# Last state of the selective scan: products with C moved to the Vector engine in column halves, with the state sum and its evacuation split to match

A Trainium2 kernel in raw Bass, reviewed for correctness before it was run.

## The reference

~~~python
import numpy as np
import jax
import jax.numpy as jnp
def _softmax(x, axis=-1):
    return jax.nn.softmax(x, axis=axis)
def _gelu(x):
    return jax.nn.gelu(x, approximate=True)
def _silu(x):
    return jax.nn.silu(x)
def _sigmoid(x):
    return jax.nn.sigmoid(x)
def _layernorm(x, axis=-1, eps=1e-05):
    m = jnp.mean(x, axis=axis, keepdims=True)
    v = jnp.var(x, axis=axis, keepdims=True)
    return (x - m) / jnp.sqrt(v + eps)
def _scatter_add(tgt, idx, src, axis=0):
    return tgt.at[idx].add(src)
def _segment_sum(src, seg, n):
    return jax.ops.segment_sum(src, seg, n)
kernel_name = 'mk_recurrent_d2_jaxref_r8_4e01af'
def setup_inputs(seed: int=0):
    np.random.seed(seed)
    _w = jnp.asarray
    def _L0_attn_setup():
        import jax, jax.numpy as jnp
        import numpy as np
        from jax import lax
        D_MODEL, D_STATE, D_CONV, EXPAND = (128, 16, 4, 2)
        D_INNER = D_MODEL * EXPAND
        LN_EPS = 1e-05
        def _silu(v):
            return v * jax.nn.sigmoid(v)
        def _forward(x, W_in, conv_w, conv_b, W_x, W_dt, b_dt, A_log, D_param, W_out, ln_g, ln_b):
            B, T, _ = x.shape
            xz = jnp.einsum('btd,ed->bte', x, W_in)
            xp, z = (xz[..., :D_INNER], xz[..., D_INNER:])
            xc = lax.conv_general_dilated(jnp.transpose(xp, (0, 2, 1)), conv_w, window_strides=(1,), padding=[(D_CONV - 1, 0)], feature_group_count=D_INNER, dimension_numbers=('NCH', 'OIH', 'NCH')) + conv_b[None, :, None]
            xc = _silu(jnp.transpose(xc, (0, 2, 1)))
            ssm = jnp.einsum('bti,si->bts', xc, W_x)
            Bp, Cp = (ssm[..., :D_STATE], ssm[..., D_STATE:])
            dt = jax.nn.softplus(jnp.einsum('bti,oi->bto', xc, W_dt) + b_dt)
            A = -jnp.exp(A_log)
            def step(h, inp):
                x_t, b_t, c_t, dt_t = inp
                dA = jnp.exp(dt_t[..., None] * A)
                h = dA * h + dt_t[..., None] * b_t[:, None, :] * x_t[..., None]
                y_t = jnp.einsum('bds,bs->bd', h, c_t)
                return (h, y_t)
            h0 = jnp.zeros((B, D_INNER, D_STATE), dtype=x.dtype)
            tm = lambda a: jnp.moveaxis(a, 1, 0)
            _, ys = lax.scan(step, h0, (tm(xc), tm(Bp), tm(Cp), tm(dt)))
            y = jnp.moveaxis(ys, 0, 1)
            mu = jnp.mean(y, axis=-1, keepdims=True)
            var = jnp.mean((y - mu) ** 2, axis=-1, keepdims=True)
            y = (y - mu) * lax.rsqrt(var + LN_EPS) * ln_g + ln_b
            y = y + xc * D_param
            y = y * _silu(z)
            return jnp.einsum('bti,di->btd', y, W_out)
        key = jax.random.key(seed)
        ks = jax.random.split(key, 12)
        B, T = (4, 256)
        x = jax.random.normal(ks[0], (B, T, D_MODEL), dtype=jnp.float32)
        W_in = jax.random.normal(ks[1], (2 * D_INNER, D_MODEL), dtype=jnp.float32) * D_MODEL ** (-0.5)
        conv_w = jax.random.normal(ks[2], (D_INNER, 1, D_CONV), dtype=jnp.float32) * D_CONV ** (-0.5)
        conv_b = jax.random.normal(ks[3], (D_INNER,), dtype=jnp.float32) * 0.01
        W_x = jax.random.normal(ks[4], (2 * D_STATE, D_INNER), dtype=jnp.float32) * D_INNER ** (-0.5)
        dt_init_std = D_INNER ** (-0.5)
        W_dt = jax.random.uniform(ks[5], (D_INNER, D_INNER), minval=-dt_init_std, maxval=dt_init_std, dtype=jnp.float32)
        dt = jnp.exp(jax.random.uniform(ks[6], (D_INNER,)) * (np.log(0.1) - np.log(0.001)) + np.log(0.001))
        b_dt = dt + jnp.log(-jnp.expm1(-dt))
        A_log = jnp.log(jnp.arange(1, D_STATE + 1, dtype=jnp.float32) * 0.5)
        D_param = jnp.ones((D_INNER,), dtype=jnp.float32)
        W_out = jax.random.normal(ks[7], (D_MODEL, D_INNER), dtype=jnp.float32) * D_MODEL ** (-0.5)
        ln_g = jnp.ones((D_INNER,), dtype=jnp.float32)
        ln_b = jnp.zeros((D_INNER,), dtype=jnp.float32)
        return {'x': x, 'W_in': W_in, 'conv_w': conv_w, 'conv_b': conv_b, 'W_x': W_x, 'W_dt': W_dt, 'b_dt': b_dt, 'A_log': A_log, 'D_param': D_param, 'W_out': W_out, 'ln_g': ln_g, 'ln_b': ln_b}
    _L0_attn_in = _L0_attn_setup()
    def _L0_ffn_setup():
        import jax, jax.numpy as jnp
        import numpy as np
        H = 128
        E = 8
        B, S = (4, 256)
        key = jax.random.key(seed)
        k1, k2, k3, k4 = jax.random.split(key, 4)
        x = jax.random.normal(k1, (B, S, H), dtype=jnp.float32)
        wg = jax.random.normal(k2, (H, E), dtype=jnp.float32) * 0.02
        W = jax.random.normal(k3, (E, H, H), dtype=jnp.float32) * 0.02
        b = jax.random.normal(k4, (E, H), dtype=jnp.float32) * 0.02
        return {'x': x, 'wg': wg, 'W': W, 'b': b}
    _L0_ffn_in = _L0_ffn_setup()
    def _L1_attn_setup():
        import jax, jax.numpy as jnp
        import numpy as np
        B, T, D, H = (4, 256, 128, 16)
        HD = D // H
        ROPE_BASE = 10000.0
        def rotate_half(x):
            x1 = x[..., ::2]
            x2 = x[..., 1::2]
            return jnp.stack((-x2, x1), axis=-1).reshape(x.shape)
        def rope_tables(seq_len, dim, dtype=jnp.float32):
            inv = 1.0 / ROPE_BASE ** (jnp.arange(0, dim, 2, dtype=jnp.float32) / dim)
            t = jnp.arange(seq_len, dtype=jnp.float32)
            freqs = jnp.einsum('i,j->ij', t, inv)
            emb = jnp.concatenate((freqs, freqs), axis=-1)
            return (jnp.cos(emb).astype(dtype)[None, None], jnp.sin(emb).astype(dtype)[None, None])
        key = jax.random.key(seed)
        ks = jax.random.split(key, 9)
        s = 0.02
        return {'x': jax.random.normal(ks[0], (B, T, D), jnp.float32), 'Wq': jax.random.normal(ks[1], (D, D), jnp.float32) * s, 'bq': jnp.zeros((D,), jnp.float32), 'Wk': jax.random.normal(ks[2], (D, D), jnp.float32) * s, 'bk': jnp.zeros((D,), jnp.float32), 'Wv': jax.random.normal(ks[3], (D, D), jnp.float32) * s, 'bv': jnp.zeros((D,), jnp.float32), 'Wo': jax.random.normal(ks[4], (D, D), jnp.float32) * s, 'bo': jnp.zeros((D,), jnp.float32)}
    _L1_attn_in = _L1_attn_setup()
    def _L1_ffn_setup():
        import jax, jax.numpy as jnp
        import numpy as np
        N, T, D = (4, 512, 128)
        NUM_EXPERTS = 8
        EXPERT_CAP = 2.0
        MLP_RATIO = 4
        HIDDEN = MLP_RATIO * D
        key = jax.random.key(seed)
        k1, k2, k3, k4 = jax.random.split(key, 4)
        x = jax.random.normal(k1, (N, T, D), dtype=jnp.float32)
        gate_w = jax.random.truncated_normal(k2, -2.0, 2.0, (D, NUM_EXPERTS), dtype=jnp.float32) * 0.02
        w1 = jax.random.normal(k3, (NUM_EXPERTS, D, HIDDEN), dtype=jnp.float32) * 0.02
        w2 = jax.random.normal(k4, (NUM_EXPERTS, HIDDEN, D), dtype=jnp.float32) * 0.02
        return {'x': x, 'gate_w': gate_w, 'w1': w1, 'w2': w2}
    _L1_ffn_in = _L1_ffn_setup()
    _d = {'L0_attn_x': _L0_attn_in['x'], 'L0_attn_W_in': _L0_attn_in['W_in'], 'L0_attn_conv_w': _L0_attn_in['conv_w'], 'L0_attn_conv_b': _L0_attn_in['conv_b'], 'L0_attn_W_x': _L0_attn_in['W_x'], 'L0_attn_W_dt': _L0_attn_in['W_dt'], 'L0_attn_b_dt': _L0_attn_in['b_dt'], 'L0_attn_A_log': _L0_attn_in['A_log'], 'L0_attn_D_param': _L0_attn_in['D_param'], 'L0_attn_W_out': _L0_attn_in['W_out'], 'L0_attn_ln_g': _L0_attn_in['ln_g'], 'L0_attn_ln_b': _L0_attn_in['ln_b'], 'L0_ffn_wg': _L0_ffn_in['wg'], 'L0_ffn_W': _L0_ffn_in['W'], 'L0_ffn_b': _L0_ffn_in['b'], 'L1_attn_Wq': _L1_attn_in['Wq'], 'L1_attn_bq': _L1_attn_in['bq'], 'L1_attn_Wk': _L1_attn_in['Wk'], 'L1_attn_bk': _L1_attn_in['bk'], 'L1_attn_Wv': _L1_attn_in['Wv'], 'L1_attn_bv': _L1_attn_in['bv'], 'L1_attn_Wo': _L1_attn_in['Wo'], 'L1_attn_bo': _L1_attn_in['bo'], 'L1_ffn_gate_w': _L1_ffn_in['gate_w'], 'L1_ffn_w1': _L1_ffn_in['w1'], 'L1_ffn_w2': _L1_ffn_in['w2']}
    _x0 = _d['L0_attn_x']
    _d['L0_attn_x'] = jax.random.normal(jax.random.fold_in(jax.random.key(seed), 1), (4, 1024, 128), dtype=_x0.dtype)
    del _x0
    return _d
def reference(L0_attn_x, L0_attn_W_in, L0_attn_conv_w, L0_attn_conv_b, L0_attn_W_x, L0_attn_W_dt, L0_attn_b_dt, L0_attn_A_log, L0_attn_D_param, L0_attn_W_out, L0_attn_ln_g, L0_attn_ln_b, L0_ffn_wg, L0_ffn_W, L0_ffn_b, L1_attn_Wq, L1_attn_bq, L1_attn_Wk, L1_attn_bk, L1_attn_Wv, L1_attn_bv, L1_attn_Wo, L1_attn_bo, L1_ffn_gate_w, L1_ffn_w1, L1_ffn_w2):
    def _L0_attn_ref(x, W_in, conv_w, conv_b, W_x, W_dt, b_dt, A_log, D_param, W_out, ln_g, ln_b):
        import jax, jax.numpy as jnp
        import numpy as np
        from jax import lax
        D_MODEL, D_STATE, D_CONV, EXPAND = (128, 16, 4, 2)
        D_INNER = D_MODEL * EXPAND
        LN_EPS = 1e-05
        def _silu(v):
            return v * jax.nn.sigmoid(v)
        def _forward(x, W_in, conv_w, conv_b, W_x, W_dt, b_dt, A_log, D_param, W_out, ln_g, ln_b):
            B, T, _ = x.shape
            xz = jnp.einsum('btd,ed->bte', x, W_in)
            xp, z = (xz[..., :D_INNER], xz[..., D_INNER:])
            xc = lax.conv_general_dilated(jnp.transpose(xp, (0, 2, 1)), conv_w, window_strides=(1,), padding=[(D_CONV - 1, 0)], feature_group_count=D_INNER, dimension_numbers=('NCH', 'OIH', 'NCH')) + conv_b[None, :, None]
            xc = _silu(jnp.transpose(xc, (0, 2, 1)))
            ssm = jnp.einsum('bti,si->bts', xc, W_x)
            Bp, Cp = (ssm[..., :D_STATE], ssm[..., D_STATE:])
            dt = jax.nn.softplus(jnp.einsum('bti,oi->bto', xc, W_dt) + b_dt)
            A = -jnp.exp(A_log)
            def step(h, inp):
                x_t, b_t, c_t, dt_t = inp
                dA = jnp.exp(dt_t[..., None] * A)
                h = dA * h + dt_t[..., None] * b_t[:, None, :] * x_t[..., None]
                y_t = jnp.einsum('bds,bs->bd', h, c_t)
                return (h, y_t)
            h0 = jnp.zeros((B, D_INNER, D_STATE), dtype=x.dtype)
            tm = lambda a: jnp.moveaxis(a, 1, 0)
            _, ys = lax.scan(step, h0, (tm(xc), tm(Bp), tm(Cp), tm(dt)))
            y = jnp.moveaxis(ys, 0, 1)
            mu = jnp.mean(y, axis=-1, keepdims=True)
            var = jnp.mean((y - mu) ** 2, axis=-1, keepdims=True)
            y = (y - mu) * lax.rsqrt(var + LN_EPS) * ln_g + ln_b
            y = y + xc * D_param
            y = y * _silu(z)
            return jnp.einsum('bti,di->btd', y, W_out)
        return _forward(x, W_in, conv_w, conv_b, W_x, W_dt, b_dt, A_log, D_param, W_out, ln_g, ln_b)
    def _L0_ffn_ref(x, wg, W, b):
        import jax, jax.numpy as jnp
        import numpy as np
        H = 128
        E = 8
        B, S = (4, 256)
        Bb, Ss, Hh = x.shape
        Ee = wg.shape[1]
        T = Bb * Ss
        C = T // Ee
        xt = x.reshape(T, Hh)
        logits = xt @ wg
        probs = jax.nn.softmax(logits, axis=-1)
        idx = jnp.argmax(probs, axis=-1)
        mask = jax.nn.one_hot(idx, Ee, dtype=xt.dtype)
        locations = jnp.cumsum(mask, axis=0) - mask
        mask = mask * (locations < C).astype(xt.dtype)
        gate = jnp.sum(probs * mask, axis=-1)
        loc_s = jnp.sum(locations * mask, axis=-1).astype(jnp.int32)
        loc_oh = jax.nn.one_hot(loc_s, C, dtype=xt.dtype)
        dispatch = mask[:, :, None] * loc_oh[:, None, :]
        combine = gate[:, None, None] * dispatch
        exp_in = jnp.einsum('tec,th->ech', dispatch, xt)
        exp_out = jnp.einsum('ech,efh->ecf', exp_in, W) + b[:, None, :]
        out = jnp.einsum('tec,ecf->tf', combine, exp_out)
        return out.reshape(Bb, Ss, Hh)
    def _L1_attn_ref(x, Wq, bq, Wk, bk, Wv, bv, Wo, bo):
        import jax, jax.numpy as jnp
        import numpy as np
        B, T, D, H = (4, 256, 128, 16)
        HD = D // H
        ROPE_BASE = 10000.0
        def rotate_half(x):
            x1 = x[..., ::2]
            x2 = x[..., 1::2]
            return jnp.stack((-x2, x1), axis=-1).reshape(x.shape)
        def rope_tables(seq_len, dim, dtype=jnp.float32):
            inv = 1.0 / ROPE_BASE ** (jnp.arange(0, dim, 2, dtype=jnp.float32) / dim)
            t = jnp.arange(seq_len, dtype=jnp.float32)
            freqs = jnp.einsum('i,j->ij', t, inv)
            emb = jnp.concatenate((freqs, freqs), axis=-1)
            return (jnp.cos(emb).astype(dtype)[None, None], jnp.sin(emb).astype(dtype)[None, None])
        b, t, d = x.shape
        def proj(W, bias):
            return (x @ W.T + bias).reshape(b, t, H, HD).transpose(0, 2, 1, 3)
        q, k, v = (proj(Wq, bq), proj(Wk, bk), proj(Wv, bv))
        cos, sin = rope_tables(t, HD, x.dtype)
        q = q * cos + rotate_half(q) * sin
        k = k * cos + rotate_half(k) * sin
        scale = 1.0 / jnp.sqrt(jnp.asarray(HD, x.dtype))
        attn = jnp.einsum('bhqd,bhkd->bhqk', q, k) * scale
        attn = jax.nn.softmax(attn, axis=-1)
        out = jnp.einsum('bhqk,bhkd->bhqd', attn, v)
        out = out.transpose(0, 2, 1, 3).reshape(b, t, d)
        return out @ Wo.T + bo
    def _L1_ffn_ref(x, gate_w, w1, w2):
        import jax, jax.numpy as jnp
        import numpy as np
        N, T, D = (4, 512, 128)
        NUM_EXPERTS = 8
        EXPERT_CAP = 2.0
        MLP_RATIO = 4
        HIDDEN = MLP_RATIO * D
        x = x.astype(jnp.float32)
        n, t, d = x.shape
        k = int(EXPERT_CAP * t / NUM_EXPERTS)
        scores = jnp.einsum('ntd,de->nte', x, gate_w)
        probs = jax.nn.softmax(scores, axis=-1)
        probs = jnp.transpose(probs, (0, 2, 1))
        g, m = jax.lax.top_k(probs, k)
        xin = jax.vmap(lambda xb, mb: xb[mb])(x, m)
        h = jax.nn.gelu(jnp.einsum('nekd,edf->nekf', xin, w1))
        h = jnp.einsum('nekf,efd->nekd', h, w2)
        weighted = g[..., None] * h
        flat_idx = (m + jnp.arange(n, dtype=m.dtype)[:, None, None] * t).reshape(-1)
        out = jnp.zeros((n * t, d), dtype=jnp.float32).at[flat_idx].add(weighted.reshape(-1, d))
        out = out.reshape(n, t, d)
        return out.astype(jnp.bfloat16)
    x = L0_attn_x
    xn = _layernorm(x, axis=-1)
    s = _L0_attn_ref(xn, L0_attn_W_in, L0_attn_conv_w, L0_attn_conv_b, L0_attn_W_x, L0_attn_W_dt, L0_attn_b_dt, L0_attn_A_log, L0_attn_D_param, L0_attn_W_out, L0_attn_ln_g, L0_attn_ln_b)
    g = _silu(_L0_ffn_ref(xn, L0_ffn_wg, L0_ffn_W, L0_ffn_b))
    x = x + s * g
    xn = _layernorm(x, axis=-1)
    s = _L1_attn_ref(xn, L1_attn_Wq, L1_attn_bq, L1_attn_Wk, L1_attn_bk, L1_attn_Wv, L1_attn_bv, L1_attn_Wo, L1_attn_bo)
    g = _silu(_L1_ffn_ref(xn, L1_ffn_gate_w, L1_ffn_w1, L1_ffn_w2))
    x = x + s * g
    return x
_drawn_inputs = setup_inputs
def setup_inputs(seed=0):
    import zlib
    import numpy as np
    out = dict(_drawn_inputs(seed))
    spreads = {'L0_attn_D_param': (1.0, 0.6),
     'L0_attn_ln_g': (1.0, 0.6),
     'L0_attn_ln_b': (0.0, 0.8),
     'L1_attn_bq': (0.0, 0.8),
     'L1_attn_bk': (0.0, 0.8),
     'L1_attn_bv': (0.0, 0.8),
     'L1_attn_bo': (0.0, 0.8)}
    factors = {'L0_attn_W_in': 2.709,
     'L0_attn_conv_w': 2.673,
     'L0_attn_conv_b': 8.0,
     'L0_attn_W_x': 3.276,
     'L0_attn_W_dt': 8.0,
     'L0_attn_b_dt': 4.968,
     'L0_attn_A_log': 5.168,
     'L0_ffn_wg': 2.812,
     'L0_ffn_b': 8.0,
     'L1_attn_Wq': 8.0,
     'L1_attn_Wk': 8.0,
     'L1_attn_Wv': 8.0,
     'L1_attn_Wo': 8.0,
     'L1_ffn_gate_w': 8.0,
     'L1_ffn_w1': 8.0,
     'L1_ffn_w2': 8.0}
    for name, (base, spread) in spreads.items():
        noise = np.random.default_rng([zlib.crc32(name.encode()), seed]).standard_normal(out[name].shape)
        drawn = base * np.exp(spread * noise) if base else spread * noise
        out[name] = jnp.asarray(drawn.astype(out[name].dtype))
    for name, factor in factors.items():
        out[name] = (out[name] * factor).astype(out[name].dtype)
    return out
~~~

## The kernel before

This version passed the check below.

Parts that the change does not touch are left out, as marked.

~~~python
from contextlib import ExitStack
import numpy as np
import concourse.bass as bass
from concourse import mybir
F32 = mybir.dt.float32
BF16 = mybir.dt.bfloat16
I32 = mybir.dt.int32
ALU = mybir.AluOpType
ACT = mybir.ActivationFunctionType
AX_X = mybir.AxisListType.X
P = 128
B, T, D = 4, 1024, 128
NBLK = T // P
HALF = T // 2
DI, NH2 = 256, 2
NS = 16
TAPS = 4
E = 8
CAP0 = B * T // E
K1 = 2 * T // E
H, HD = 16, 8
HG = 4
HID = 512
EPS = 1e-5
PARTS = 96
LOWEST = float(np.finfo(np.float32).min)
ONE_BITS = 29
def mixed_layers(nc, t, out):
    with ExitStack() as ctx:
        def sb(name, shape, dt=F32, stack=ctx):
            return stack.enter_context(nc.sbuf_tensor(name, shape, dt))
        def sem(name):
            return ctx.enter_context(nc.semaphore(name))
        ps = ctx.enter_context(nc.psum_tensor("ps", [P, 8, HALF], F32))
        def banks(b, n, parts=P):
            return ps[0:parts, b:b + n, :].rearrange("p b c -> p (b c)")
        def over(ap, axis, n):
            v = ap.unsqueeze(axis)
            shape = list(v.shape)
# ... lines 40 to 152 left out
        parts_dram = nc.dram_tensor("parts_dram", (2, 3, P, T), BF16, kind="Internal").ap()
        top_dram = nc.dram_tensor("top_dram", (3, H * NBLK, P), BF16, kind="Internal").ap()
# ... lines 155 to 167 left out
        N_LOADS = 16 * len(loads)
# ... lines 169 to 174 left out
        TOP_AHEAD = 4
        HALF_AHEAD = 2
        HID_AHEAD = 16
        DVE_PART = 5 * T // 8
        EXP_AHEAD = 5
        TILE = (0, 1, 2, 0, 1, 2, 0, 1)
        LAG = (2, 2, 5, 3, 3, 3, 3, 3)
# ... lines 182 to 184 left out
        def alone(engine):
            engine.sem_inc(S("passed"), 1)
        cols = [slice(c * HALF, (c + 1) * HALF) for c in range(2)]
        block = ctx.enter_context(nc.Block())
        @block.sync
        def _(sp):
# ... lines 191 to 197 left out
            def store_parts(b, i):
                sp.wait_ge(S("qk_parts_ready"), 2 * b + i + 1)
                sp.dma_start(parts_dram[i].rearrange("j p t -> p j t"), qk_parts[i]).then_inc(S(f"parts_stored{i}"), 16)
            sp.sem_inc(S(f"ops_loaded{H // 2}"), 1)
            def first_weights(b):
                for e in range(2):
# ... lines 204 to 206 left out
            def sequence(b, more):
# ... lines 208 to 221 left out
                load_ops(k_op, 1, H // 2)
                with sp.Fori(1, E // 2) as e2:
                    for i in range(2):
                        e = e2 * 2 + i
                        sp.wait_ge(S("hid_used"), 8 * (b * E + e) - 8 + HID_AHEAD)
                        sp.dma_start(w1[i][:], t["w1"][e]).then_inc(S(f"expert_loaded{i}"), 16)
                        sp.dma_start(w2[i][:], t["w2"][e].rearrange("(m p) d -> p m d", p=P)).then_inc(S(f"expert_loaded{i}"), 16)
                sp.wait_ge(S("top_parts_ready"), b + 1)
                sp.dma_start(top_dram.rearrange("j r q -> r j q"), top_parts[:]).then_inc(S("top_stored"), 16)
                sp.wait_ge(S("top_stored"), 16 * b + 16)
                sp.dma_start(q_op[72:75], top_dram.rearrange("j (h k) q -> j h (k q)", h=H)).then_inc(S("top_loaded"), 16)
                if more:
                    first_weights(b + 1)
                sp.wait_ge(S("out_ready"), b + 2)
                sp.dma_start(out[b].rearrange("(k p) d -> p k d", p=P), x_all[:, b]).then_inc(S("stored"), 16)
            first_weights(0)
            with sp.Fori(0, B - 1) as b:
                sequence(b, True)
            sequence(B - 1, False)
            sp.wait_ge(S("stored"), 16 * B)
        @block.gpsimd
        def _(pool):
            pool.wait_ge(S("w_loaded"), N_LOADS)
            for k in range(TAPS):
                i = nc.gpsimd.tensor_tensor(w_tap[:, k, :], w_in[:, 0:DI], tap_b[:, k, :], ALU.mult)
            i.then_inc(S("taps_ready"), 1)
            pool.sem_inc(S("hc_ready"), 2)
            def times_c(i, n):
                pool.wait_ge(S("scanned"), n + 3)
                pool.wait_ge(S("c_ready"), n + 2)
                pool.wait_ge(S("summed"), n + 1)
                nc.gpsimd.tensor_tensor(hc[i][:, 0, DVE_PART:], hs[i][:, 0, DVE_PART:], c_sb[i][:, DVE_PART:], ALU.mult)
                nc.gpsimd.tensor_tensor(hc[i][:, 1], hs[i][:, 1], c_sb[i][:], ALU.mult).then_inc(S("hc_ready"), 1)
            with pool.Fori(0, B) as b:
                for n, h in enumerate((1, 0)):
                    pool.wait_ge(S("u1_ready"), 2 * b + n + 1)
                    nc.gpsimd.tensor_tensor(hc[0][:, h], hs[1][:, h], dA[0][:, h], ALU.subtract).then_inc(S("lost_ready"), 1)
                with pool.Fori(0, NS // 2) as s2:
                    for i in range(2):
                        times_c(i, b * NS + s2 * 2 + i)
            with pool.Fori(0, B) as b:
                pool.wait_ge(S("acc_zero"), b + 1)
                alone(pool)
                with pool.Fori(0, E) as e:
                    for c in range(2):
                        n = (b * E + e) * 2 + c
                        pool.wait_ge(S("weighted_ready"), n + 2)
                        pool.wait_ge(S("acc_done"), n + 2)
                        nc.gpsimd.tensor_tensor(acc[:, cols[c]], acc[:, cols[c]], weighted, ALU.add).then_inc(S("acc_done"), 1)
        @block.scalar
        def _(act):
            A = nc.scalar.activation
            act.wait_ge(S("w_loaded"), N_LOADS)
            A(a_exp[:], a_log[:], ACT.Exp).then_inc(S("a_exp_ready"), 1)
            act.sem_inc(S("c_ready"), 1)
            act.wait_ge(S("setup"), 1)
            def norms(n):
                act.wait_ge(S("var_ready"), n + 1)
                A(std[:], mv[:, :, 1], ACT.Sqrt, bias=eps_col[:]).then_inc(S("std_ready"), 1)
                for b in range(B):
                    act.wait_ge(S("xnT_ps"), n * B + b + 1)
                    A(xnT_all[:, b, TAPS - 1:], banks(2 * (b % 3), 2), ACT.Copy).then_inc(S("xnT_ready"), 1)
                act.wait_ge(S("lg_ready"), n + 1)
                A(ex[:], lg[:], ACT.Exp).then_inc(S("ex_ready"), 1)
            def decay(i, s, n):
                act.wait_ge(S("scanned"), n + 1)
                act.wait_ge(S("dt_seen"), 1)
                A(dA[i][:, :, 1:], dt_[:, :, 1:], ACT.Exp, scale=a_neg[:, bass.ds(s, 1)]).then_inc(S("decay_ready"), 1)
            def keep_c(i, n):
                act.wait_ge(S("c_ps"), n + 1)
                act.wait_ge(S("hc_ready"), n + 1)
                act.wait_ge(S("c_used"), n + 1)
                A(c_sb[i][:], banks(2, 2), ACT.Copy).then_inc(S("c_ready"), 1)
            def front(b):
                act.wait_ge(S("conv_ps"), 2 * b + 1)
# ... lines 297 to 304 left out
                A(mid[64:96, :], rest[64:96, :], ACT.Copy).then_inc(S("part2"), 1)
            def middle(b):
                for n, h in enumerate((1, 0)):
                    act.wait_ge(S("dt_ps"), 2 * b + 2)
                    if h == 0:
                        act.wait_ge(S("relu_ready"), 2 * b + 1)
                    A(dt_[:, h, :], banks(2 + 2 * h, 2), ACT.Abs, bias=b_dt[:, h:h + 1]).then_inc(S("abs_ready"), 1)
                for n, h in enumerate((1, 0)):
                    act.wait_ge(S("abs_ready"), 2 * b + n + 1)
                    A(dA[0][:, h], dt_[:, h], ACT.Exp, scale=-1.0).then_inc(S("u_ready"), 1)
                for n, h in enumerate((1, 0)):
                    act.wait_ge(S("u_ready"), 2 * b + n + 1)
                    A(dA[1][:, h], dA[0][:, h], ACT.Ln, bias=1.0).then_inc(S("ln_ready"), 1)
                act.wait_ge(S("bc_ps"), b + 1)
                A(bc[:], banks(0, 2, PARTS), ACT.Copy).then_inc(S("part1"), 1)
                for h in range(NH2):
                    i = A(skip[:, h, :], xc[:, h, :], ACT.Identity, scale=d_par[:, h:h + 1], bias=ln_b[:, h:h + 1])
                i.then_inc(S("skip_ready"), 1)
                act.wait_ge(S("rest_ready"), 2 * b + 2)
                A(bc[32:64, :], rest[32:64, :], ACT.Copy)
                A(mid[64:96, :], rest[64:96, :], ACT.Copy).then_inc(S("part2"), 1)
                act.wait_ge(S("dt_ready"), 2 * b + 2)
                for i in range(2):
                    decay(i, i, b * NS + i)
                act.wait_ge(S("ffn_done"), b * E + E + 2)
                A(s_gT[:], banks(6, 2), ACT.Silu).then_inc(S("s_g_ready"), 1)
                for i in range(2):
                    keep_c(i, b * NS + i)
                with act.Fori(1, NS // 2) as s2:
                    for i in range(2):
                        decay(i, s2 * 2 + i, b * NS + s2 * 2 + i)
                        keep_c(i, b * NS + s2 * 2 + i)
            def tail(b):
                act.wait_ge(S("summed"), b * NS + NS + 2)
                for c in range(2):
                    A(hs[0][:, :, cols[c]], y_ps(c), ACT.Copy).then_inc(S("y_ready"), 1)
                for c in range(2):
                    act.wait_ge(S("yc_ready"), 2 * b + c + 1)
                    A(dA[0][:, :, cols[c]], hs[1][:, :, cols[c]], ACT.Square).then_inc(S("sq_ready"), 1)
                for c in range(2):
                    act.wait_ge(S("yvar_ps"), 2 * b + c + 1)
                    A(c_sb[0][:, cols[c]], ps[:, 2 + c, :], ACT.Ln, bias=eps_col[:]).then_inc(S("lnvar"), 1)
                for c in range(2):
                    act.wait_ge(S("lnvar"), 2 * b + c + 1)
                    A(c_sb[1][:, cols[c]], c_sb[0][:, cols[c]], ACT.Exp, scale=-0.5).then_inc(S("yrstd_ready"), 1)
                for c in range(2):
                    act.wait_ge(S("z_ps"), 2 * b + c + 1)
                    A(zs[:, :, cols[c]], y_ps(c), ACT.Silu).then_inc(S("zs_ready"), 1)
            norms(0)
            front(0)
            with act.Fori(0, B - 1) as b:
                middle(b)
                tail(b)
                front(b + 1)
            middle(B - 1)
            tail(B - 1)
            norms(1)
            act.sem_inc(S("s_half"), HALF_AHEAD)
            act.sem_inc(S("hid_ready"), 2)
            act.sem_inc(S("gate_sb_ready"), 1)
            act.wait_ge(S("w1_loaded"), N_LOADS1)
            def first_gates(b):
                act.wait_ge(S("gpadT_ps"), b + 1)
                A(gparts1[:], banks(4, 2, PARTS), ACT.Copy).then_inc(S("gpart1"), 1)
            def second_gates(b):
                act.wait_ge(S("grest_ready"), b + 1)
                A(gparts1[32:64, :], grest[32:64, :], ACT.Copy)
                A(gmid[64:96, :], grest[64:96, :], ACT.Copy).then_inc(S("gpart2"), 1)
            def first_part(b, i):
# ... lines 374 to 378 left out
            def middle(b):
# ... lines 380 to 404 left out
                expert(b * E + 1, nothing)
                with act.Fori(1, E // 2 - 1) as e2:
                    for i in range(2):
                        def halves_between(c, step):
# ... lines 409 to 422 left out
                def keep_o(ng):
                    act.wait_ge(S("pv_done"), ng * 8 + 8 + 2)
                    A(o_T[:], banks(6, 2), ACT.Copy).then_inc(S("o_ready"), 1)
                def exp_group(g, first=False):
                    m0 = (b * 4 + g) * 8
                    exps(0, m0)
                    if not first:
                        keep_o(b * 4 + g - 1)
                    exps(1, m0 + 1)
                    with act.Fori(1, NBLK // 2) as k2:
                        for i in range(2):
                            exps(i, m0 + k2 * 2 + i)
                act.wait_ge(S("acc_done"), 2 * E * b + 2 * E + 2)
                exp_group(0, first=True)
                with act.Fori(1, H // HG) as g:
                    exp_group(g)
# ... lines 439 to 465 left out
        def _(dve):
            V = nc.vector
# ... lines 468 to 502 left out
            def router(n, result):
# ... lines 504 to 506 left out
                dve.wait_ge(S("m8_ready"), n + 1)
                V.tensor_tensor(lg[:], logits, over(m8[:], 2, E), ALU.subtract).then_inc(S("lg_ready"), 1)
                dve.wait_ge(S("ex_ready"), n + 1)
                V.tensor_reduce(s8[:], ex[:], AX_X, ALU.add).then_inc(S("s8_ready"), 1)
                dve.wait_ge(S("s8_ready"), n + 1)
                V.reciprocal(r8[:], s8[:]).then_inc(S("r8_ready"), 1)
                dve.wait_ge(S("r8_ready"), n + 1)
                V.tensor_tensor(result, ex[:], over(r8[:], 2, E), ALU.mult).then_inc(S("probs_ready"), 1)
                dve.wait_ge(S("probs_ready"), n + 1)
            def second_parts(parts, bank, n):
# ... lines 517 to 519 left out
            def third_parts(parts, n):
                dve.wait_ge(S("rest_ready"), n + 1)
                dve.wait_ge(S("part2"), n + 1)
                V.tensor_tensor(parts[64:96, :], rest[64:96, :], mid[64:96, :], ALU.subtract).then_inc(S("parts_ready"), 1)
            def times_c(i, n):
                dve.wait_ge(S("c_ready"), n + 2)
                dve.wait_ge(S("summed"), n + 1)
                dve.wait_ge(S("scanned"), n + 3)
                V.tensor_tensor(hc[i][:, 0, 0:DVE_PART], hs[i][:, 0, 0:DVE_PART], c_sb[i][:, 0:DVE_PART],
                                ALU.mult).then_inc(S("c_used"), 1)
            def scan_step(i, n, first=False):
                dve.wait_ge(S("b_ps"), n + 1)
                dve.wait_ge(S("hc_ready"), n + 1)
                dve.wait_ge(S("c_used"), n + 1)
                V.tensor_tensor(hs[i][:], xc[:], over(banks(0, 2), 1, NH2), ALU.mult).then_inc(S("b_used"), 1)
                if not first:
                    times_c(1 - i, n - 1)
                dve.wait_ge(S("b_used"), n + 2)
                dve.wait_ge(S("decay_ready"), n + 1)
                h = hs[i][:].rearrange("p h t -> p (h t)")
                V.tensor_tensor_scan(h, dA[i][:].rearrange("p h t -> p (h t)"), h, 0.0,
                                     ALU.mult, ALU.add).then_inc(S("scanned"), 1)
            norms(0)
            dve.wait_ge(S("w_loaded"), N_LOADS)
            router(0, probs0[:])
            V.tensor_reduce(pmax[:], probs0[:], AX_X, ALU.max).then_inc(S("pmax_ready"), 1)
            dve.wait_ge(S("pmax_ready"), 1)
            V.tensor_tensor(eqw[:], probs0[:], over(pmax[:], 2, E), ALU.is_equal).then_inc(S("eq_ready"), 1)
            dve.wait_ge(S("eq_ready"), 1)
            V.tensor_tensor(eqw[:], eqw[:], over(rank_w[:], 1, B * NBLK), ALU.mult).then_inc(S("eqw_ready"), 1)
            dve.wait_ge(S("eqw_ready"), 1)
            V.tensor_reduce(first[:], eqw[:], AX_X, ALU.max).then_inc(S("first_ready"), 1)
            dve.wait_ge(S("first_ready"), 1)
            V.tensor_tensor(choice_bf[:], eqw[:], over(first[:], 2, E), ALU.is_equal).then_inc(S("choice_ready"), 1)
            V.tensor_tensor(choice[:], eqw[:], over(first[:], 2, E), ALU.is_equal).then_inc(S("choice_f32_ready"), 1)
            dve.wait_ge(S("pos_ps"), 1)
            dve.wait_ge(S("choice_f32_ready"), 1)
# ... lines 557 to 565 left out
            def middle(b):
# ... lines 567 to 572 left out
                dve.wait_ge(S("dt_ps"), 2 * b + 1)
                for h in range(NH2):
                    if h == 1:
                        dve.wait_ge(S("abs_ready"), 2 * b + 1)
                    V.tensor_scalar(hs[0][:, h, :], banks(2 + 2 * h, 2), b_dt[:, h:h + 1], 0.0, ALU.add,
                                    ALU.max).then_inc(S("relu_ready"), 1)
                for n, h in enumerate((1, 0)):
                    dve.wait_ge(S("u_ready"), 2 * b + n + 1)
                    V.tensor_scalar(hs[1][:, h], dA[0][:, h], 1.0, -1.0, ALU.add, ALU.add).then_inc(S("u1_ready"), 1)
                expert_in(0, 1)
                for n, h in enumerate((1, 0)):
                    dve.wait_ge(S("ln_ready"), 2 * b + n + 1)
                    V.tensor_tensor(hs[0][:, h], hs[0][:, h], dA[1][:, h], ALU.add).then_inc(S("relu_ln_ready"), 1)
                second_parts(bc, 0, 2 * b + 1)
                expert_in(2)
                for n, h in enumerate((1, 0)):
                    dve.wait_ge(S("lost_ready"), 2 * b + n + 1)
                    dve.wait_ge(S("relu_ln_ready"), 2 * b + n + 1)
                    V.tensor_tensor(dt_[:, h], hs[0][:, h], hc[0][:, h], ALU.subtract).then_inc(S("dt_ready"), 1)
                    expert_in(3 + n)
                for i in range(2):
                    V.memset(dA[i][:, :, 0:1], 0.0)
                dve.wait_ge(S("dt_ready"), 2 * b + 2)
                dve.wait_ge(S("skip_ready"), b + 1)
                V.tensor_tensor(xc[:], dt_[:], xc[:], ALU.mult).then_inc(S("dtx_ready"), 1)
                expert_in(5)
                third_parts(bc, 2 * b + 1)
                expert_in(6, 7)
                scan_step(0, b * NS, first=True)
                scan_step(1, b * NS + 1)
                with dve.Fori(1, NS // 2) as s2:
                    for i in range(2):
                        scan_step(i, b * NS + s2 * 2 + i)
                times_c(1, b * NS + NS - 1)
            def tail(b, more):
                if more:
                    front(b + 1)
                for c in range(2):
                    dve.wait_ge(S("ymean_ps"), 2 * b + c + 1)
                    V.tensor_tensor(hs[1][:, :, cols[c]], hs[0][:, :, cols[c]], over(ps[:, c, :], 1, NH2),
                                    ALU.subtract).then_inc(S("yc_ready"), 1)
                for c in range(2):
                    dve.wait_ge(S("yc_ready"), 2 * b + c + 1)
                    dve.wait_ge(S("yrstd_ready"), 2 * b + c + 1)
                    V.tensor_tensor(hc[0][:, :, cols[c]], hs[1][:, :, cols[c]], over(c_sb[1][:, cols[c]], 1, NH2),
                                    ALU.mult).then_inc(S("yn_ready"), 1)
                for c in range(2):
                    dve.wait_ge(S("yn_ready"), 2 * b + c + 1)
                    for h in range(NH2):
                        i = V.scalar_tensor_tensor(hc[1][:, h, cols[c]], hc[0][:, h, cols[c]], ln_g[:, h:h + 1],
                                                   skip[:, h, cols[c]], ALU.mult, ALU.add)
                    i.then_inc(S("yd_ready"), 1)
                for c in range(2):
                    dve.wait_ge(S("yd_ready"), 2 * b + c + 1)
                    dve.wait_ge(S("zs_ready"), 2 * b + c + 1)
                    V.tensor_tensor(hc[0][:, :, cols[c]], hc[1][:, :, cols[c]], zs[:, :, cols[c]], ALU.mult).then_inc(S("mix_ready"), 1)
                if more:
                    second_parts(gparts, 6, 2 * b + 2)
                for c in range(2):
                    dve.wait_ge(S("s0_ps"), 2 * b + c + 1)
                    V.tensor_tensor(c_sb[0][:, cols[c]], s_gT[:, cols[c]], ps[:, 2 + c, :], ALU.mult).then_inc(S("sg_ready"), 1)
                for c in range(2):
                    dve.wait_ge(S("sgT_ps"), 2 * b + c + 1)
                    x_half = x_all[:, b, c * NBLK // 2:(c + 1) * NBLK // 2].rearrange("p k d -> p (k d)")
                    V.tensor_tensor(x_half, x_half, ps[:, c, :], ALU.add).then_inc(S("x1_ready"), 1)
                if more:
                    third_parts(gparts, 2 * b + 2)
            front(0)
            second_parts(gparts, 6, 0)
            third_parts(gparts, 0)
            with dve.Fori(0, B - 1) as b:
                middle(b)
                tail(b, True)
            middle(B - 1)
            tail(B - 1, False)
            dve.wait_ge(S("x1_ready"), 2 * B + 1)
            norms(1)
# ... lines 650 to 655 left out
            V.memset(v_grp[:, :, :, HD:HD + 1], 1.0).then_inc(S("setup1"), 1)
            dve.sem_inc(S("top_done"), TOP_AHEAD)
            dve.sem_inc(S("out_ready"), 1)
            dve.sem_inc(S("weighted_ready"), 1)
            dve.sem_inc(S("top_out"), 2)
            dve.sem_inc(S("acc_done"), 2)
            dve.sem_inc(S("thr_step"), 1)
            def by_block(ap):
                return over(ap, 2, NBLK)
            with dve.Fori(0, ONE_BITS + 1) as i:
                dve.wait_ge(S("thr_step"), i + 1)
                V.tensor_tensor(cand[:], thr[:], bit[:], ALU.bitwise_or).then_inc(S("cand_ready"), 1)
# ... lines 668 to 722 left out
            def middle(b):
# ... lines 724 to 774 left out
                def divide(g):
# ... lines 776 to 780 left out
                    V.tensor_tensor(att[:, :, bass.ds(g * HG * HD, HG * HD)].rearrange("p k (j d) -> p k j d", j=HG),
                                    o[:, :, :, 0:HD], over(rsum[:], 3, HD), ALU.mult).then_inc(S("att_ready"), 1)
                group_v(0)
                with dve.Fori(1, H // HG) as g:
# ... lines 785 to 817 left out
        def _(pe):
            M = nc.tensor.matmul
# ... lines 820 to 827 left out
            def norms(n, wg):
# ... lines 829 to 842 left out
                logits(B - 1).then_inc(S("lg_ps"), 1)
            def spread(s, bank, done):
                for c in range(2):
                    i = M(ps[:, bank + c, :], pick[:, s, :], bc[:, cols[c]], start=True, stop=True)
                i.then_inc(S(done), 1)
            def spread_b(s, n):
                pe.wait_ge(S("b_used"), n + 1)
                spread(s, 0, "b_ps")
            def spread_c(s, n):
                pe.wait_ge(S("c_ready"), n + 1)
                spread(s + NS, 2, "c_ps")
            def sum_states(i, n):
                pe.wait_ge(S("hc_ready"), n + 3)
                pe.wait_ge(S("c_used"), n + 3)
                for h in range(NH2):
                    for c in range(2):
                        m = M(ps[:, 4 + 2 * h + c, :], ident[:], hc[i][:, h, cols[c]], start=False, stop=False,
                              skip_group_check=True)
                m.then_inc(S("summed"), 1)
            def conv(b, h, c):
                for k in range(TAPS):
# ... lines 864 to 867 left out
            def gates(b):
                pe.wait_ge(S("gate0_ready"), b + 1)
                for k in range(NBLK):
                    i = nc.tensor.transpose(ps[0:PARTS, 6 + k // 4, (k % 4) * P:(k % 4 + 1) * P], gate0[:, k, :], ident[:])
                i.then_inc(S("gateT_ps"), 1)
            def z_path(b):
                for c in range(2):
                    for h in range(NH2):
                        i = M(ps[:, 4 + 2 * h + c, :], w_in[:, DI + h * P:DI + (h + 1) * P],
                              xnT_all[:, b, TAPS - 1 + c * HALF:TAPS - 1 + (c + 1) * HALF], start=True, stop=True)
                    i.then_inc(S("z_ps"), 1)
            def middle(b):
                pe.wait_ge(S("xc_ready"), 2 * b + 2)
                for h in range(NH2):
                    for c in range(2):
                        for k in range(NH2):
                            i = M(ps[:, 2 + 2 * h + c, :], w_dt[:, k, h * P:(h + 1) * P], xc[:, k, cols[c]],
                                  start=(k == 0), stop=(k == NH2 - 1))
                    i.then_inc(S("dt_ps"), 1)
                pe.wait_ge(S("x1_ready"), 2 * b + 1)
                for c in range(2):
                    for k in range(NH2):
                        i = M(ps[0:PARTS, c, :], w_x[:, k, :], xc[:, k, cols[c]], start=(k == 0), stop=(k == NH2 - 1))
                i.then_inc(S("bc_ps"), 1)
                pe.wait_ge(S("parts_ready"), 2 * b + 2)
                pe.wait_ge(S("relu_ready"), 2 * b + 2)
                pe.wait_ge(S("abs_ready"), 2 * b + 2)
                for c in range(2):
                    M(ps[:, 6 + c, :], b_e0[:], gateT[:, cols[c]], start=True, stop=False, skip_group_check=True)
                def gate_out(e):
                    if e >= 2:
                        pe.wait_ge(S("xg_ready"), b * E + e - 1)
                    for c in range(2):
                        i = M(ps[:, 2 + 2 * (e % 2) + c, :], pick[:, e, :], gparts[:, cols[c]], start=True, stop=True)
                    i.then_inc(S("gate_ps"), 1)
                gate_out(0)
                for e in range(E):
                    if e + 1 < E:
                        gate_out(e + 1)
                    pe.wait_ge(S("xg_ready"), b * E + e + 1)
                    for c in range(2):
                        i = M(ps[:, 6 + c, :], w_e0[:, e, :], xg[e % 2][:, cols[c]], start=False, stop=(e == E - 1),
                              skip_group_check=True)
                    i.then_inc(S("ffn_done"), 1)
                pe.wait_ge(S("parts_ready"), 2 * b + 3)
                n0 = b * NS
                spread_b(0, n0)
                for s in range(2):
                    spread_b(s + 1, n0 + s + 1)
                    spread_c(s, n0 + s)
                    if s == 0:
                        pe.wait_ge(S("s_g_ready"), b + 1)
                        for k in range(4):
                            M(ps[:, 4 + k, :], zeros_bf[:, 0:P], zeros_bf[:], start=True, stop=False, skip_group_check=True)
                with pe.Fori(1, NS // 2 - 1) as s2:
                    for i in range(2):
                        s = s2 * 2 + i
                        spread_c(s, n0 + s)
                        spread_b(s + 1, n0 + s + 1)
                        sum_states(i, n0 + s - 2)
                for s in (NS - 2, NS - 1):
                    if s < NS - 1:
                        spread_b(s + 1, n0 + s + 1)
                    spread_c(s, n0 + s)
                    sum_states(s % 2, n0 + s - 2)
                sum_states(0, n0 + NS - 2)
                sum_states(1, n0 + NS - 1)
            def over_channels(b, src, bank, ready, done):
                for c in range(2):
                    pe.wait_ge(S(ready), 2 * b + c + 1)
                    for k in range(NH2):
                        i = M(ps[:, bank + c, :], mean_w[:], src[:, k, cols[c]], start=(k == 0), stop=(k == NH2 - 1))
                    i.then_inc(S(done), 1)
            def tail(b, more):
                over_channels(b, hs[0], 0, "y_ready", "ymean_ps")
                z_path(b)
                over_channels(b, dA[0], 2, "sq_ready", "yvar_ps")
                if more:
                    pe.wait_ge(S("yc_ready"), 2 * b + 2)
                    conv(b + 1, 0, 0)
                    conv(b + 1, 0, 1)
                    pe.wait_ge(S("zs_ready"), 2 * b + 2)
                    gates(b + 1)
                    conv(b + 1, 1, 0)
                for c in range(2):
                    pe.wait_ge(S("mix_ready"), 2 * b + c + 1)
                    for k in range(NH2):
                        i = M(ps[:, 2 + c, :], w_out[:, k, :], hc[0][:, k, cols[c]], start=(k == 0), stop=(k == NH2 - 1))
                    i.then_inc(S("s0_ps"), 1)
                if more:
                    conv(b + 1, 1, 1)
                    pe.wait_ge(S("xc_ready"), 2 * b + 3)
                for c in range(2):
                    pe.wait_ge(S("sg_ready"), 2 * b + c + 1)
                    for k in range(NBLK // 2):
                        kk = c * NBLK // 2 + k
                        i = nc.tensor.transpose(ps[:, c, k * P:(k + 1) * P], c_sb[0][:, kk * P:(kk + 1) * P], ident[:])
                    i.then_inc(S("sgT_ps"), 1)
            norms(0, wg0)
            pe.wait_ge(S("taps_ready"), 1)
            for h in range(NH2):
                for c in range(2):
                    conv(0, h, c)
            pe.wait_ge(S("choice_ready"), 1)
            ch = choice_bf[:].rearrange("p k e -> p (k e)")
            M(ps[:, 7, 0:B * NBLK * E], before_tok[:], ch, start=True, stop=False, skip_group_check=True)
            for k in range(1, B * NBLK):
                i = M(ps[:, 7, k * E:B * NBLK * E], ones_bf[:], ch[:, 0:(B * NBLK - k) * E], start=False,
                      stop=(k == B * NBLK - 1), skip_group_check=True)
            i.then_inc(S("pos_ps"), 1)
            gates(0)
            with pe.Fori(0, B - 1) as b:
                middle(b)
                tail(b, True)
            middle(B - 1)
            tail(B - 1, False)
            norms(1, wg1)
            def count(what, bank):
# ... lines 986 to 988 left out
                return i
            with pe.Fori(0, ONE_BITS + 1) as i:
                pe.wait_ge(S("over_ready"), i + 1)
                count(over_thr, 0).then_inc(S("count_ps"), 1)
            pe.wait_ge(S("split_ready"), 1)
            count(over_thr, 0)
            ranks = ps[:, 1, 0:B * NBLK * E].rearrange("p (b k e) -> p b k e", b=B, e=E)
            M(ranks, before_tok[:], at_thr[:], start=True, stop=False, skip_group_check=True)
            for k in range(1, NBLK):
                i = M(ranks[:, :, k:, :], ones_bf[:], at_thr[:, :, 0:NBLK - k, :], start=False, stop=(k == NBLK - 1),
                      skip_group_check=True)
            i.then_inc(S("ranks_ps"), 1)
            pe.wait_ge(S("w1_loaded"), N_LOADS1)
            pe.wait_ge(S("setup1"), 2)
            pe.wait_ge(S("need_ready"), 5)
            pe.sem_inc(S("pv_done"), 2)
            pe.sem_inc(S("exp_done"), EXP_AHEAD)
            pe.sem_inc(S("hid_used"), HID_AHEAD)
            def project(b, i, j):
                for c in range(2):
                    m = M(ps[:, 2 * j + c, :], w_qk[:, 2 * i + j, :], xT[:, cols[c]], start=True, stop=True)
                if j == 1:
                    m.then_inc(S("qk_ps"), 1)
            def front_gates(b):
                pe.wait_ge(S("gpad_ready"), b + 1)
                for k in range(NBLK):
                    m = nc.tensor.transpose(ps[0:PARTS, 4 + k // 4, (k % 4) * P:(k % 4 + 1) * P], gpad[:, k, :], ident[:])
                m.then_inc(S("gpadT_ps"), 1)
            def front_k(b):
# ... lines 1018 to 1024 left out
            def middle(b):
                def score(h, v):
                    n = (b * H + h) * NBLK + v
                    lag = 1 if v == 0 else 3
                    k = v % NBLK
                    for c, bank, done in ((1, 3 + v % 2, "s_far_ps"), (0, v % 3, "s_near_ps")):
                        if c == 1:
                            pe.wait_ge(S("s_half"), n - 1 + HALF_AHEAD)
                        else:
                            pe.wait_ge(S("top_done"), n + 1 - lag + TOP_AHEAD)
                        M(ps[:, bank, :], q_op[:, h + v // NBLK, k * P:(k + 1) * P], k_op[:, h + v // NBLK, cols[c]],
                          start=True, stop=True).then_inc(S(done), 1)
                def expert(e, i, between):
                    n = b * E + e
                    pe.wait_ge(S(f"expert_loaded{i}"), b * 128 + (e - i) * 16 + 32)
                    for c in range(2):
                        pe.wait_ge(S("hid_ready"), 8 * n + 4 * c + 1)
                        M(ps[:, 5 + c, :], pick[:, e, :], gparts1[:, cols[c]], start=True, stop=True).then_inc(S("gate1_ps"), 1)
                        def up(q):
                            if q == 1:
# ... lines 1045 to 1047 left out
                            M(ps[:, 5 + (c + 1 + q) % 2, :], w1[i][:, q * P:(q + 1) * P], xT[:, cols[c]],
                              start=True, stop=True).then_inc(S("hid_ps"), 1)
                        def down(q):
                            pe.wait_ge(S("hid_ready"), 8 * n + 4 * c + q + 3)
# ... lines 1052 to 1081 left out
                pe.wait_ge(S("top_out"), (b + 1) * P // 2 + 2)
                nc.tensor.transpose(ps[:, 0, 0:P], top[:], ident[:]).then_inc(S("top_ps"), 1)
                for i in range(2):
                    expert(E - 2 + i, i, nothing)
# ... lines 1086 to 1102 left out
                def turn_o(g):
                    pe.wait_ge(S("o_ready"), b * 4 + g + 1)
                    turn(lambda k: o_T[:, k * P:(k + 1) * P], 6).then_inc(S("o_ps"), 1)
                    pe.wait_ge(S("att_ready"), b * 4 + g + 1)
                def score_group(g, first=False):
                    scores(g, 0)
                    if not first:
# ... lines 1110 to 1148 left out
def rotary_tables():
    inv = (np.float32(1.0) / np.float32(10000.0) ** (np.arange(0, HD, 2, dtype=np.float32) / np.float32(HD)))
    angle = np.arange(T, dtype=np.float32)[None, :] * inv[:, None].astype(np.float32)
    angle = np.tile(np.concatenate([angle, angle]), (H, 1)).astype(np.float32)
    sign = np.where(np.arange(P) % 2 == 0, -1.0, 1.0).astype(np.float32)[:, None]
    return {"cos": np.cos(angle), "sin": sign * np.sin(angle)}
def host_constants():
# ... lines 1156 to 1161 left out
    return {
# ... lines 1163 to 1168 left out
        "rank_w": np.tile(np.arange(E, 0, -1, dtype=np.float32), (P, 1)),
    }
def kernel(**inputs):
# ... lines 1172 to 1205 left out
    aps = {k[3:]: nc.dram_tensor(k, v.shape, mybir.dt.from_np(v.dtype), kind="ExternalInput").ap()
           for k, v in arrays.items()}
    out = nc.dram_tensor("out", (B, T, D), F32, kind="ExternalOutput").ap()
# ... lines 1209 to 1212 left out
~~~

## The change

For the last of the 16 states of each sequence, the product of the scan state with C is taken off GpSimd and done wholly on the Vector engine, one half of the time columns at a time. TensorE can then add the first half into its PSUM banks while the second half is still being multiplied, and ScalarE can copy the first half of y out under a new semaphore `y_half`. GpSimd does only states 0 to 14, then bumps `hc_ready` once so that all later counts stay the same. The aim is to shorten the serial stretch between the last scan and the layer norm.

~~~diff
--- before.py
+++ after.py
@@ -255,11 +255,14 @@
             with pool.Fori(0, B) as b:
                 for n, h in enumerate((1, 0)):
                     pool.wait_ge(S("u1_ready"), 2 * b + n + 1)
                     nc.gpsimd.tensor_tensor(hc[0][:, h], hs[1][:, h], dA[0][:, h], ALU.subtract).then_inc(S("lost_ready"), 1)
-                with pool.Fori(0, NS // 2) as s2:
+                with pool.Fori(0, NS // 2 - 1) as s2:
                     for i in range(2):
                         times_c(i, b * NS + s2 * 2 + i)
+                times_c(0, b * NS + NS - 2)
+                pool.wait_ge(S("c_used"), b * NS + NS + 2)
+                pool.sem_inc(S("hc_ready"), 1)
             with pool.Fori(0, B) as b:
                 pool.wait_ge(S("acc_zero"), b + 1)
                 alone(pool)
                 with pool.Fori(0, E) as e:
@@ -334,10 +337,13 @@
                     for i in range(2):
                         decay(i, s2 * 2 + i, b * NS + s2 * 2 + i)
                         keep_c(i, b * NS + s2 * 2 + i)
             def tail(b):
-                act.wait_ge(S("summed"), b * NS + NS + 2)
-                for c in range(2):
+                for c in range(2):
+                    if c == 0:
+                        act.wait_ge(S("y_half"), b + 1)
+                    else:
+                        act.wait_ge(S("summed"), b * NS + NS + 2)
                     A(hs[0][:, :, cols[c]], y_ps(c), ACT.Copy).then_inc(S("y_ready"), 1)
                 for c in range(2):
                     act.wait_ge(S("yc_ready"), 2 * b + c + 1)
                     A(dA[0][:, :, cols[c]], hs[1][:, :, cols[c]], ACT.Square).then_inc(S("sq_ready"), 1)
@@ -602,9 +608,15 @@
                 scan_step(1, b * NS + 1)
                 with dve.Fori(1, NS // 2) as s2:
                     for i in range(2):
                         scan_step(i, b * NS + s2 * 2 + i)
-                times_c(1, b * NS + NS - 1)
+                n = b * NS + NS - 1
+                dve.wait_ge(S("c_ready"), n + 2)
+                dve.wait_ge(S("summed"), n + 1)
+                dve.wait_ge(S("scanned"), n + 3)
+                for c, done in ((0, "last_hc"), (1, "c_used")):
+                    V.tensor_tensor(hc[1][:, :, cols[c]], hs[1][:, :, cols[c]], over(c_sb[1][:, cols[c]], 1, NH2),
+                                    ALU.mult).then_inc(S(done), 1)
             def tail(b, more):
                 if more:
                     front(b + 1)
                 for c in range(2):
@@ -930,9 +942,17 @@
                         spread_b(s + 1, n0 + s + 1)
                     spread_c(s, n0 + s)
                     sum_states(s % 2, n0 + s - 2)
                 sum_states(0, n0 + NS - 2)
-                sum_states(1, n0 + NS - 1)
+                for c in range(2):
+                    if c == 0:
+                        pe.wait_ge(S("last_hc"), b + 1)
+                    else:
+                        pe.wait_ge(S("c_used"), n0 + NS + 2)
+                    for h in range(NH2):
+                        m = M(ps[:, 4 + 2 * h + c, :], ident[:], hc[1][:, h, cols[c]], start=False, stop=False,
+                              skip_group_check=True)
+                    m.then_inc(S(("y_half", "summed")[c]), 1)
             def over_channels(b, src, bank, ready, done):
                 for c in range(2):
                     pe.wait_ge(S(ready), 2 * b + c + 1)
                     for k in range(NH2):
~~~

## The check

The check is the build for the chip, then a run in the instruction-level simulator with its race detector on. The run must end, and the outputs must be finite and agree with the reference within bounds. The ways it can end:

A. it passes
B. a data race: two accesses to the same memory (SBUF, PSUM or DRAM) that nothing orders, a PSUM bank conflict among them
C. a semaphore race: a wait that different increments can meet, or an increment or clear that is not ordered with a wait and can change what the wait sees
D. deadlock or hang: instructions wait on each other for ever, whether the build finds the cycle, the simulator stops, or the run times out
E. NaN or inf turns up in an output or on the way
F. wrong values: finite, but they differ from the reference by more than the check allows
G. a read of memory that was never written or still holds another tile's data, or an access out of bounds
H. the build refuses the kernel: no space, an operand or instruction that the hardware rules do not allow, or a check of the builder such as low-precision accumulation
I. the chip stops the program with an error

## The review, before the run

Take b = 0, so n runs 0 to 15. `hc_ready` starts at 2. The other start values follow from the waits: `summed`, `c_used` and `scanned` 2, `c_ready` 1.

**Counts.**
- `hc_ready`: 7·2 trips, plus `times_c(0, ...)`, plus one `sem_inc`, is 16 per sequence, as before.
- `c_used`: 15 from `times_c` and one from the c = 1 product, so it ends at 18 = `n0 + NS + 2`. That is the value PE and Pool wait for.
- `last_hc` and `y_half` rise once per sequence and are awaited at `b + 1`.
- `summed` rises only at c = 1, to 18, as `tail` expects.

**Deadlock.** The DVE products need `c_ready` 17, `summed` 16 (state 13) and `scanned` 18. None depends on PE's new waits or Pool's new wait. No cycle.

**hc[1].** DVE overwrites all of it after `summed >= n + 1` = 16. PE has then read state 13, and Pool's write of state 13 came before that. PE reads each half behind `last_hc` or `c_used`. Safe.

**hs[0].** ScalarE overwrites the first half after `y_half`. That follows `sum_states(0, n0 + NS - 2)` in PE order, which waited for `hc_ready` 17 and `c_used` 17. It is safe provided 17 really means Pool has finished state 14.

**hs[1], c_sb[1].** Only DVE reads them for state 15. The later overwrites follow `ymean_ps` and `lnvar`, both behind the c = 1 sums. Safe.

**PSUM.** ScalarE reads banks 4 and 6 while PE adds into 5 and 7. The z path already overlaps `y_ps(0)` with those banks. `z_path` still follows both `y_ready` waits. Banks 0 to 3 are free once state 15 has been multiplied. The accumulation flags are unchanged.

**Shapes and numerics.** The product has the form of the existing `yn` product. Each bank gets the same sums. No new uninitialised read.

**Least trust: Pool's standalone increment.** The code is `times_c(0, b * NS + NS - 2)`, then `pool.wait_ge(S("c_used"), b * NS + NS + 2)`, then `pool.sem_inc(S("hc_ready"), 1)`. State 14's `tensor_tensor` raises `hc_ready` from 16 to 17 on completion, and the `sem_inc` should raise it from 17 to 18. The Trainium skill's page "PSUM — Partial Sum Buffer" says semaphore operations run on the sequencer, which waits only for earlier engine instructions to be dispatched. Pool program order therefore does not put the `sem_inc` after state 14's completion.

Does the `c_used` wait supply that order?
- DVE's last products wait for `summed` 16, which is state 13.
- `scan_step(1, 15)` waits for `hc_ready >= n + 1` = 16, state 13 again.
- `keep_c` for state 15 also waits for `hc_ready` 16.
- Only PE's `sum_states(0, 14)` waits for 17, and nothing before `c_used` 18 depends on that sum.

So no chain runs from state 14's completion on Pool to the `sem_inc`. PE's wait for `hc_ready` 17 could be met by either increment. If the `sem_inc` came first, PE would read `hc[0]` while Pool was still writing it, and ScalarE could then overwrite `hs[0]` under Pool's read.

In the ordinary schedule this does not show in the values. After scan 14, Pool has 384 + 1024 elements per partition, about 3 µs. DVE has roughly 2048 + 640 + 2048 + 2048 elements to go before `c_used` reaches 18, about 7 µs. It is an ordering fault, visible to a detector that separates sequencer increments from engine completions.

Every earlier visible `sem_inc` on a counting semaphore is an initial credit with no engine increment of that semaphore in flight, so the old version's pass does not vouch for this use. A Pool wait for `hc_ready >= b * NS + NS + 1` before the `sem_inc` would close it. If the detector treats all Pool instructions as completing in order, the version passes.

Chances: A 41%, B 7%, C 44%, D 2%, E 1%, F 2%, G 1%, H 1%, I 1%.

Forecast: C

## The result

The version failed with a semaphore race.

~~~text
SemaphoreRace: Pool (I-388) increments semaphore 119:hc_ready from 17 to 18 and is not ordered after PE (I-5718)'s wait for it >= 17, which can be met by Pool (I-384) (incremented it to 17) and also by this update: on hardware the wait may pass after either.
~~~

## The repair

A later version passed the same check. Against the failing version:

~~~diff
--- before.py
+++ after.py
@@ -255,18 +255,19 @@
             with pool.Fori(0, B) as b:
                 for n, h in enumerate((1, 0)):
                     pool.wait_ge(S("u1_ready"), 2 * b + n + 1)
                     nc.gpsimd.tensor_tensor(hc[0][:, h], hs[1][:, h], dA[0][:, h], ALU.subtract).then_inc(S("lost_ready"), 1)
                 with pool.Fori(0, NS // 2 - 1) as s2:
                     for i in range(2):
                         times_c(i, b * NS + s2 * 2 + i)
                 times_c(0, b * NS + NS - 2)
                 pool.wait_ge(S("c_used"), b * NS + NS + 2)
+                pool.wait_ge(S("hc_ready"), b * NS + NS + 1)
                 pool.sem_inc(S("hc_ready"), 1)
             with pool.Fori(0, B) as b:
                 pool.wait_ge(S("acc_zero"), b + 1)
                 alone(pool)
                 with pool.Fori(0, E) as e:
                     for c in range(2):
                         n = (b * E + e) * 2 + c
                         pool.wait_ge(S("weighted_ready"), n + 2)
                         pool.wait_ge(S("acc_done"), n + 2)
~~~

## Why

The fault is on Pool, in the three lines that close a sequence:

`times_c(0, b * NS + NS - 2)`
`pool.wait_ge(S("c_used"), b * NS + NS + 2)`
`pool.sem_inc(S("hc_ready"), 1)`

The numbers in the message place it in the first sequence, b = 0. `hc_ready` starts at 2 from `pool.sem_inc(S("hc_ready"), 2)`. The seven loop trips call `times_c` for states 0 to 13, which brings it to 16. The completion of state 14's second `tensor_tensor` brings it to 17; that is I-384 in the message. The standalone `sem_inc` brings it to 18; that is I-388.

PE's wait for 17 comes from `pe.wait_ge(S("hc_ready"), n + 3)` with n = 14, in `sum_states(0, n0 + NS - 2)`. It is meant to say that Pool has written its share of `hc[0]` for state 14. In the simulated run the order was the intended one, since the message shows I-384 making 17 and I-388 going from 17 to 18. The complaint is that nothing enforces it: with 16 on the semaphore, the `sem_inc` could make 17 itself.

Pool program order does not count. The increment on `tensor_tensor` fires when that instruction completes, while `sem_inc` is a separate instruction that does not wait for it.

The `c_used` wait does not supply the order either. `c_used` reaches 18 with DVE's c = 1 product. DVE reaches that product after waits for `c_ready` 17, `summed` 16 and `scanned` 18.
- `c_ready` 17 is `keep_c` for state 15, which waits for `hc_ready` 16.
- `summed` 16 is the sum of state 13, which waits for `hc_ready` 16.
- `scanned` 18 is `scan_step(1, 15)`, which waits for `hc_ready` 16.

Each chain ends at state 13's product. Pool's share of state 14's product lies on none of them, so `c_used` 18 leaves it possibly unfinished.

The repair adds one line before the increment: `pool.wait_ge(S("hc_ready"), b * NS + NS + 1)`. For b = 0 it waits for 17. Pool cannot reach its own `sem_inc` before that wait passes, so only state 14's completion can have made 17. PE may still see 17 or 18, but either now implies that the product is written.

This cures the fault and does not merely silence the check, because the missing order is now enforced by the program. The added wait cannot deadlock on the `sem_inc`, since state 14's product is already issued and alone brings the value to 17.

The rest of the change did not have to be altered to cure the fault. `last_hc`, `y_half`, the column halves on DVE and PE, the split wait on ScalarE and the `c_used` wait are all untouched by the repair, and the version that has them passes.

The evidence does not settle two things. No run shows a wrong value: the message shows the good order, and no comparison of outputs is printed. Whether the `c_used` wait on Pool is still needed beside the new one is not run.

## On a chip

Yes, potentially: the Trainium skill's page "PSUM — Partial Sum Buffer" says that a sequencer-only semaphore operation waits only for earlier engine instructions to be dispatched, so the `sem_inc` could supply 17 while Pool is still writing `hc[0]`, and PE could add stale products into y without an error. By the code, ScalarE could then also overwrite `hs[0]` while Pool still reads it. How often the timing would allow this is not run; DVE's long work before `c_used` reaches 18 gives Pool time to finish first, but does not ensure it.

## The review in hindsight

The review named the right lines, the right values and the right letter. The deciding step was to ask whether the `c_used` wait orders the `sem_inc` behind state 14's product. It followed each condition for `c_used` 18 back to its `hc_ready` wait and found that all of them stop at 16: "Only PE's `sum_states(0, 14)` waits for 17, and nothing before `c_used` 18 depends on that sum." It then proposed the very wait that the repair adds.

It also declined to let the earlier version's pass vouch for the new use, by observing that the earlier visible `sem_inc` calls on counting semaphores are initial credits.

One real flaw is the estimate behind "In the ordinary schedule this does not show in the values". It sets about 3 µs of Pool work against about 7 µs of DVE work as if the two ran freely side by side. The skill's page "SBUF — State Buffer" says that a DVE instruction with two SBUF inputs and a GpSimd instruction that reads SBUF exclude each other. `times_c`, the scan and the last products on DVE all have two SBUF inputs, so Pool may finish later than estimated. The forecast did not depend on this.

## What to carry to other kernels

When a standalone semaphore increment replaces one that was attached to an engine instruction, check whether an earlier instruction of the same engine still owes an increment to that semaphore. Program order does not put the standalone increment after that completion. Follow every wait in front of it back to the last value of the semaphore it really implies; if that value is short, wait on the same engine for the owed value first, as the repair here does, and check that nothing but the owed completion can supply that value.
